# A change to a kernel

A Trainium2 kernel in raw Bass. Each change is traced through the code before it is run; then its result is given, and at the end why.

## The inputs

From the reference program:

~~~python
kernel_name = 'mk_macaron_d1_jaxref_r8_1e8380'
~~~

The reference program's inputs, by name, type and shape:

~~~text
L0_attn_x: float32 [32, 256, 128]
L0_attn_in_w1: float32 [512, 128]
L0_attn_conv_w1: float32 [256, 1, 4]
L0_attn_conv_b1: float32 [256]
L0_attn_xp_w1: float32 [40, 256]
L0_attn_dtp_w1: float32 [256, 8]
L0_attn_dtp_b1: float32 [256]
L0_attn_A_log1: float32 [256, 16]
L0_attn_Dvec1: float32 [256]
L0_attn_out_w1: float32 [128, 256]
L0_attn_in_w2: float32 [512, 128]
L0_attn_conv_w2: float32 [256, 1, 4]
L0_attn_conv_b2: float32 [256]
L0_attn_xp_w2: float32 [40, 256]
L0_attn_dtp_w2: float32 [256, 8]
L0_attn_dtp_b2: float32 [256]
L0_attn_A_log2: float32 [256, 16]
L0_attn_Dvec2: float32 [256]
L0_attn_out_w2: float32 [128, 256]
L0_ffn_gate_w: float32 [8, 128]
L0_ffn_wg: float32 [8, 512, 128]
L0_ffn_wu: float32 [8, 512, 128]
L0_ffn_wd: float32 [8, 128, 512]
~~~

## The kernel

This version passes the check below. Parts that the changes do not touch are left out, as marked.

~~~python
from contextlib import ExitStack
import concourse.bass as bass
from concourse import mybir
F32 = mybir.dt.float32
F32R = mybir.dt.float32r
I32 = mybir.dt.int32
U32 = mybir.dt.uint32
ALU = mybir.AluOpType
ACT = mybir.ActivationFunctionType
AX_X = mybir.AxisListType.X
P = 128
DMA = 16
EPS = 1e-5
DVE_PRE = [f"{s}{r}" for r in (0, 1) for s in ("lo", "delta")]
ACT_PRE = [f"{s}{r}" for r in (0, 1) for s in (
    "xc0_", "xc1_", "z0_", "z1_", "hi", "relu0_", "abs0_", "relu1_", "abs1_", "exp", "ln")]
PE_PRE = [f"{s}{r}" for r in (0, 1) for s in (
    "conv0_", "conv1_", "z0_", "z1_", "xdbl", "dt0_", "dt1_")]
DVE_NORM = ["stats", "aggr"]
ACT_NORM = ["xn", "xnT", "xnTrev"]
DVE_AT = {"gate": 2, "stats": 5, "lo": 8, "size": 12}
POOL_AT = {"rstd": 7, "du": 13}
ACT_AT = {"skip": 2, "silus": 4, "hi": 7, "res": 8, "parts": 10, "ln": 11, "xn": 12, "xnT": 15}
PE_AT = {"conv": 0, "z": 5, "xdbl": 6, "out": 7, "dt": 9, "xt": 13}
SP_AT = {"rows": 9}
EARLY, MIDDLE = 11, 15
NSTATE = 16
POOL_UNITS = (5, 8, 11, 14)
MUL_LEAD, FETCH_C, FETCH_B, DECAY_LEAD, SUM_LAG = 3, 3, 5, 3, 2
ACT_TILES = 2
def pool_before(u, n):
    whole, part = divmod(n, NSTATE)
    return (u + whole) * len(POOL_UNITS) + sum(m < part for m in POOL_UNITS)
def on_pool(n):
    return n % NSTATE in POOL_UNITS
def vector_before(u, n):
    whole, part = divmod(n, NSTATE)
    return (u + whole) * (NSTATE - len(POOL_UNITS)) + sum(m not in POOL_UNITS for m in range(part))
def spread_lead(n):
    return 1 if on_pool(n - 2) else 2
def done(steps, name, turn):
    return turn * len(steps) + steps.index(name) + 1
def wait(eng, sem, value):
    if isinstance(value, int) and value <= 0:
        return
    eng.wait_ge(sem, value)
def macaron_kernel(nc, x, gateT, wgT, wuT, wdT, inT, xpT, dtpT, chan, outT, ident, tri, e_rank,
                   e_reset, tile_rank, dest, pad, out):
    T, D = x.shape
    L = 256
    NT = T // P
    NP = T // (2 * L)
    E = gateT.shape[1]
    I = wgT.shape[1] // E
    IC = I // P
    DI = inT.shape[2] // 2
    C = DI // P
    NS = 16
    RK = dtpT.shape[1]
    KW = 4
    BC = 2 * NS
    LOW = 2 * BC
    ROWS = LOW + BC + RK
    S = 2
    W = S * L
    G = 4
    NG = NT // G
    HT = 2
    TP = HT * P
    TILES = -(-(2 * T + E * (TP - 1)) // TP)
    TILES = -(-TILES // 4) * 4
    assert D == P and C == 2 and I == 512 and W == 512 and NG == NP and NG % 2 == 0
    CONV, CB, DTB, DSK, ALOG = 0, 4, 5, 6, 7
    xn_rows = nc.dram_tensor("token_rows", [T, D], F32, kind="Internal").ap()
    rows = nc.dram_tensor("state_rows", [2, 2 * NS, W], F32, kind="Internal").ap()
    yt = nc.dram_tensor("token_outputs", [2 * T + 4 * TP, D], F32, kind="Internal").ap()
    with ExitStack() as ctx:
        def sb(name, shape, dt=F32):
            return ctx.enter_context(nc.sbuf_tensor(name, shape, dt))
        def sem(name):
            return ctx.enter_context(nc.semaphore(name))
        X = sb("X", [P, NT, D])
# ... lines 83 to 92 left out
        negA = sb("negA", [P, 2, C, NS])
        id_sb = sb("id_sb", [P, P])
        tri_sb = sb("tri_sb", [P, P])
        ones_sb = sb("ones_sb", [P, P])
        half = sb("half", [P, NT])
        dest_sb = sb("dest_sb", [P, NT, 2])
# ... lines 99 to 104 left out
        MV = sb("MV", [P, G, 2])
# ... lines 106 to 122 left out
        R = 4
        CW = C * W
        BUF = R * (3 * CW + W) + 3 * CW
        buf = sb("buf", [P, BUF])
        PARTS = 2 * TP + 2 * TP + 4 * I + 4 * I
        with nc.sbuf_tensor("parts", [P, PARTS], F32R) as parts:
# ... lines 129 to 131 left out
        def carve(at, n):
            return buf[:, at:at + n]
# ... lines 134 to 144 left out
        COLS, NB, POOL_B = TILES * HT, 8, 6
        EP = P // G
# ... lines 147 to 157 left out
        LG = carve(11312, NT * E).rearrange("p (t e) -> p t e", e=E)
        O12 = carve(11824, 2 * E * NT).rearrange("p (k e t) -> p k e t", k=2, e=E)
        MK = carve(12848, E * NT).rearrange("p (e t) -> p e t", e=E)
        CS = carve(13360, E * NT)
        ST = carve(13872, NT * 6).rearrange("p (t k) -> p t k", k=6)
# ... lines 163 to 168 left out
        SLp = carve(11088, 2 * NT).bitcast(I32)
        dA = over[:, 0:R * CW].rearrange("p (b c s t) -> p b c s t", b=R, c=C, s=S)
        hs = carve(0, R * CW).rearrange("p (b w) -> p b w", b=R)
        hC = carve(R * CW, R * CW).rearrange("p (b w) -> p b w", b=R)
        Cs = carve(2 * R * CW, R * W).rearrange("p (b w) -> p b w", b=R)
        rest = R * (2 * CW + W)
        prod = carve(rest, 2 * CW).rearrange("p (b w) -> p b w", b=2)
        Bs = carve(rest + 2 * CW, 2 * W).rearrange("p (b w) -> p b w", b=2)
        tmp = over[:, R * CW:(R + 1) * CW]
        xnT = carve(rest + 3 * CW, 2 * W).rearrange("p (b s t) -> p b s t", b=2, s=S)
        gat = carve(rest + 4 * CW, CW)
        assert rest + 5 * CW + 2 * KW * DI == BUF and 14256 + TILES * E <= BUF - 2 * KW * DI
        tapW = carve(BUF - 2 * KW * DI, 2 * KW * DI).rearrange("p (r j d) -> p r j d", r=2, j=KW)
        tap_diag = carve(BUF - 2 * KW * DI, 2 * KW * DI).rearrange("p (k j d) -> p k j d", k=2 * C, j=KW)
        BCs = [sb(f"BCs{r}", [ROWS, W], F32R) for r in (0, 1)]
        bc_out = sb("bc_out", [BC, W])
        xc = [unit[0], unit[4]]
        zs = [unit[1], unit[5]]
        delta = [unit[2], unit[6]]
        du = [unit[3], unit[7]]
        pairs = [ctx.enter_context(nc.psum_tensor(f"bank{2 * i}_{2 * i + 1}", [P, 1024], F32)) for i in range(4)]
        bank = [pairs[i // 2][:, (i % 2) * 512:(i % 2 + 1) * 512] for i in range(8)]
        B_bank = bank[2:4]
        def decay_bank(n, c):
            return bank[1] if c else B_bank[(vector_before(0, n) - 1) % 2]
        names = """
            fetch_turn rstd_turn out_turn aggr_turn loaded_x0 loaded_x1 loaded_x2 loaded_x3 loaded_s loaded_m
            loaded_w pad_in y_pre0 y_pre1 y_pre2 y_pre3 y_in0 y_in1 y_in2 y_in3 consts xn_stored0 xn_stored1 xn_stored2 xn_stored3 iota_done
            hot_pe hot_part is_col hot_pool hot_act ids_ready
            gate_spread shift_all_done xn_act lT_pe lT_act lback_pe stats_done dve_norm act_norm xt_pre vareps_done rstd_done xn_done xt_done xnT_done
            logit_done logits_act route_dve route_pe route_act xin0 xin1 xin2
            xin3 st0 st1 st2 st3 turned_pe xhi_act xlo_dve whi_act wlo_dve gate_pe up_pe
            silu_act hid_dve down_pe yo_act comb_done comb_first stored diff_done mask_done slots_done
            experts_done expA_done dtp_zeroed diag_ready taps_spread taps_ready parts_ready skip_done gated du_done dve_pre
            act_pre pe_pre vareps_pre rstd_pre shift_pre res_done pe_post negA_done bcB_ready bc_copied bc_stored C_in0 C_in1 C_in2 C_in3 B_in0 B_in1 dA_ready
            dP_ready0 dP_ready1 mul_done pool_mul_done scan_done0 scan_done1 hC_ready y_done""".split()
        s = {n: sem(n) for n in names}
        block = ctx.enter_context(nc.Block())
        @block.sync
        def _(sp):
            for dst, src in [(id_sb[:, :], ident), (tri_sb[:, :], tri), (gate_sb[:, :], gateT),
                             (rank_sb[:, :], e_rank), (er_sb[:, :], e_reset), (tn_sb[:, :], tile_rank),
                             (dest_sb[:, :, :], dest)]:
                sp.dma_start(dst, src).then_inc(s["loaded_s"], DMA)
            for j in range(4):
                t0, t1 = j * NT // 4, (j + 1) * NT // 4
                sp.dma_start(X[:, t0:t1, :], x[t0 * P:t1 * P, :].rearrange("(t p) d -> p t d", p=P)
                             ).then_inc(s[f"loaded_x{j}"], DMA)
            def store_tokens(m, g):
                sp.wait_ge(s["xn_done"], m * NG + g + 1)
                sp.wait_ge(s["xn_act"], m * NG + g + 1)
                sp.dma_start(xn_rows[g * G * P:(g + 1) * G * P, :].rearrange("(t p) d -> p t d", p=P),
                             rowsN[:, g % 4, :, :]).then_inc(s[f"xn_stored{g % 4}"], DMA)
            for g in range(NG):
                store_tokens(0, g)
            sp.wait_ge(s["dtp_zeroed"], 1)
            for dst, src in [(in_sb[:, :, :], inT.rearrange("r p n -> p r n")),
                             (xp_sb[:, :, :, :], xpT.rearrange("r p c n -> p r c n")),
                             (dtp_sb[BC:BC + RK, :, :], dtpT.rearrange("r k n -> k r n")),
                             (dtp_sb[LOW + BC:, :, :], dtpT.rearrange("r k n -> k r n")),
                             (ch[:, :, :, :], chan.rearrange("r p c n -> p r c n")),
                             (out_sb[:, :, :, :], outT.rearrange("r p c n -> p r c n"))]:
                sp.dma_start(dst, src).then_inc(s["loaded_m"], DMA)
            def outputs_there(m):
                for b in range(4):
                    sp.wait_ge(s[f"st{b}"], (m + 1) * TILES // 4 * HT * DMA)
            def y_rows(g):
                return yt[bass.ds(g * (2 * G * P), 2 * G * P), :].rearrange("(t p k) d -> p t k d", p=P, k=2)
            outputs_there(0)
            def load_early(g):
                wait(sp, s["comb_done"], g - 3)
                sp.dma_start(y_pre[:, g % 4, :, :, :], y_rows(g)).then_inc(s[f"y_pre{g % 4}"], DMA)
            for g in range(EARLY):
                load_early(g)
            def store_rows(u, r):
                sp.wait_ge(s["bc_copied"], u + 1)
                sp.dma_start(rows[r, :, :], bc_out[:, :]).then_inc(s["bc_stored"], DMA)
            def fetch_C(u, r, n):
                if n == 0:
                    sp.wait_ge(s["bc_stored"], (u + 1) * DMA)
                    sp.sem_inc(s["fetch_turn"], 1)
                wait(sp, s["hC_ready"], u * NS + n + 1 - R)
                sp.dma_start(Cs[:, n % R, :], rows[r, NS + n:NS + n + 1, :].broadcast_to([P, W])
                             ).then_inc(s[f"C_in{n % R}"], DMA)
            def fetch_B(u, r, n):
                j = POOL_UNITS.index(n)
                wait(sp, s["pool_mul_done"], pool_before(u, n) - 1)
                sp.dma_start(Bs[:, j % 2, :], rows[r, n:n + 1, :].broadcast_to([P, W])
                             ).then_inc(s[f"B_in{j % 2}"], DMA)
            def pair_rows(p, last):
# ... lines 259 to 278 left out
            for p in range(1, NP - 1):
                pair_rows(p, False)
            pair_rows(NP - 1, True)
            sp.wait_ge(s["gated"], 2 * NP)
            sp.dma_start(wg_sb, wgT).then_inc(s["loaded_w"], DMA)
            sp.dma_start(wu_sb, wuT).then_inc(s["loaded_w"], DMA)
# ... lines 285 to 299 left out
        def _(pool):
            pool.memset(ones_sb[:, :], 1.0).then_inc(s["consts"], 1)
            pool.memset(half[:, :], -0.5).then_inc(s["consts"], 1)
            pool.memset(dtp_sb[:, :, :], 0.0).then_inc(s["dtp_zeroed"], 1)
            pool.dma_start(pad_sb[:, :], pad).then_inc(s["pad_in"], DMA)
            def moe(m):
# ... lines 306 to 309 left out
                NBATCH = 2 * NT // NB
                for k in range(NBATCH):
                    pool.wait_ge(s["is_col"], m * NBATCH + k + 1)
                    wait(pool, s["hot_pe"], m * NBATCH + k - 1)
                    pool.tensor_tensor(hot_col[:, k % 2, 0:POOL_B, :], is_col[:, k % 2, 0:POOL_B, :],
                                       dest1[:, k * NB:k * NB + POOL_B].unsqueeze(2).broadcast_to([P, POOL_B, COLS]),
                                       ALU.mult).then_inc(s["hot_pool"], 1)
                def get_tokens(i):
                    wait(pool, s["turned_pe"], m * TILES + i - 3)
                    pool.sem_inc(s["out_turn"], 1)
                    for h in range(HT):
                        pool.indirect_dma_start(
                            out=xin[:, i % 4, h, :], out_offset=None, in_=xn_rows[:, :],
                            in_offset=bass.IndirectOffsetOnAxis(ap=slot_token[:, i * HT + h:i * HT + h + 1], axis=0)
                        ).then_inc(s[f"xin{i % 4}"], DMA)
                def put_outputs(i):
                    pool.wait_ge(s["yo_act"], m * TILES + i + 1)
                    pool.sem_inc(s["out_turn"], 1)
                    for h in range(HT):
                        pool.indirect_dma_start(
                            out=yt[:, :], out_offset=bass.IndirectOffsetOnAxis(
                                ap=slot_out[:, i * HT + h:i * HT + h + 1], axis=0),
                            in_=yo[:, i % 4, h, :], in_offset=None).then_inc(s[f"st{i % 4}"], DMA)
# ... lines 333 to 342 left out
            def rstd(p):
                pool.wait_ge(s["dve_norm"], done(DVE_NORM, "aggr", p))
                pool.sem_inc(s["rstd_turn"], 1)
                pool.tensor_scalar(ve[:, G:2 * G], MV[:, :, 0], -1.0, None, ALU.mult)
                pool.tensor_scalar(ve[:, 0:G], MV[:, :, 1], EPS, None, ALU.add).then_inc(s["vareps_pre"], 1)
                pool.wait_ge(s["vareps_pre"], p + 1)
                pool.tensor_tensor(rs[:, 0:G], ve[:, 0:G], half[:, 0:G], ALU.pow).then_inc(s["rstd_pre"], 1)
                pool.wait_ge(s["rstd_pre"], p + 1)
                pool.tensor_tensor(shift[:, :], ve[:, G:2 * G], rs[:, 0:G], ALU.mult).then_inc(s["shift_pre"], 1)
            def product(p, r, n):
# ... lines 353 to 358 left out
                else:
                    wait(pool, s["scan_done1"], (u - 1) * NS + POOL_UNITS[j - 2] + 1)
                pool.wait_ge(s["du_done"], u + 1)
                pool.tensor_tensor(prod[:, j % 2, :].rearrange("p (c w) -> p c w", c=C),
                                   du[r].rearrange("p (c w) -> p c w", c=C),
                                   Bs[:, j % 2, :].unsqueeze(1).broadcast_to([P, C, W]),
                                   ALU.mult).then_inc(s["pool_mul_done"], 1)
            def times_C(p, r, n):
                u = p * 2 + r
                N = u * NS + n
                b = n % R
                pool.wait_ge(s["scan_done1"], N + 1)
                pool.wait_ge(s[f"C_in{b}"], (u * (NS // R) + n // R + 1) * DMA)
                wait(pool, s["y_done"], N + 1 - R)
                pool.tensor_tensor(hC[:, b, :].rearrange("p (c w) -> p c w", c=C),
                                   hs[:, b, :].rearrange("p (c w) -> p c w", c=C),
                                   Cs[:, b, :].unsqueeze(1).broadcast_to([P, C, W]),
                                   ALU.mult).then_inc(s["hC_ready"], 1)
            def pair(p, first, last):
                for r in range(2):
                    for n in range(NS):
                        times_C(p, r, n)
                        if n + MUL_LEAD < NS and on_pool(n + MUL_LEAD):
                            product(p, r, n + MUL_LEAD)
                        if r == 0 and not last and n == POOL_AT["rstd"]:
                            rstd(p + 1)
                        if n == POOL_AT["du"] and not (last and r == 1):
                            size_times_input(p + r, 1 - r)
            def size_times_input(p, r):
                pool.wait_ge(s["dve_pre"], done(DVE_PRE, f"delta{r}", p))
                pool.tensor_tensor(du[r], delta[r], xc[r], ALU.mult).then_inc(s["du_done"], 1)
            rstd(0)
            size_times_input(0, 0)
# ... lines 392 to 397 left out
        def _(dve):
            V = nc.vector
            seq = [0]
            def chain(ins, name="route_dve", count=0):
                if name == "route_dve":
                    seq[0] += 1
                    count = seq[0]
                ins.then_inc(s[name], 1)
                dve.wait_ge(s[name], count)
# ... lines 407 to 411 left out
            def moe(m):
# ... lines 413 to 418 left out
                def stats(g):
                    for t in range(G):
                        ins = V.bn_stats(ST[:, bass.ds(g * G + t, 1), :], X[:, bass.ds(g * G + t, 1), :])
                    ins.then_inc(s["stats_done"], 1)
# ... lines 423 to 438 left out
                def normalise(g, rows):
                    for t in range(ACT_TILES, G):
                        ins = V.tensor_scalar(rows[:, t:t + 1, :], X[:, bass.ds(g * G + t, 1), :],
                                              mean[:, bass.ds(g * G + t, 1)], rs[:, bass.ds(g * G + t, 1)],
                                              ALU.subtract, ALU.mult)
                    return ins
                def normalise_for_logits(g):
                    wait(dve, s["xt_done"], m * NG + g - 3)
                    wait(dve, s[f"xn_stored{g % 4}"], (m * NG + g) // 4 * DMA)
                    normalise(g, rowsN[:, g % 4, :, :]).then_inc(s["xn_done"], 1)
# ... lines 449 to 510 left out
                NBATCH = 2 * NT // NB
# ... lines 512 to 525 left out
                chain(V.tensor_scalar(te[:, :], tef[:, :], float(E - 1), None, ALU.min), "experts_done", m + 1)
# ... lines 527 to 534 left out
                def low_x(i, b):
                    dve.wait_ge(s["xhi_act"], m * TILES + i + 1)
                    wait(dve, s["up_pe"], 2 * (m * TILES + i) - 2)
                    V.tensor_tensor(x_lo[:, b, :], bank[6][:, 0:TP], x_hi[:, b, :].bitcast(F32),
                                    ALU.subtract).then_inc(s["xlo_dve"], 1)
                def expert_of(i):
                    return dve.value_load(te[0:1, bass.ds(i, 1)], min_val=0, max_val=E - 1)
                def low_w(i, q, e):
                    dve.wait_ge(s["whi_act"], m * TILES + i + 1)
                    wait(dve, s["up_pe"], 2 * (m * TILES + i) - 2)
                    for k, w in ((0, wg_sb), (1, wu_sb)):
                        V.tensor_tensor(w_lo[:, q % 2, k * I:(k + 1) * I], w[:, bass.ds(e * I, I)],
                                        w_hi[:, q % 2, k * I:(k + 1) * I].bitcast(F32), ALU.subtract)
                    wait(dve, s["down_pe"], m * TILES + i - 3)
                    V.tensor_copy(wd_e[:, q, :].rearrange("p (c d) -> p c d", d=D),
                                  wd_sb[:, bass.ds(e * IC, IC), :]).then_inc(s["wlo_dve"], 1)
                def hidden(i, b, h):
                    H = 2 * (m * TILES + i) + h
                    dve.wait_ge(s["silu_act"], H + 1)
                    dve.wait_ge(s["up_pe"], H + 1)
                    wait(dve, s["down_pe"], m * TILES + i - 1)
                    V.tensor_tensor(hid[:, b, h * 2 * TP:(h + 1) * 2 * TP], sg[:, h, :], bank[2 + h][:, :],
                                    ALU.mult).then_inc(s["hid_dve"], 1)
                def four(k):
                    for q in range(4):
                        i = k * 4 + q
                        more = not (isinstance(i, int) and i == TILES - 1)
                        if more:
                            e = expert_of(i + 1)
                            low_x(i + 1, (q + 1) % 2)
                        if more:
                            low_w(i + 1, (q + 1) % 4, e)
                        hidden(i, q % 2, 0)
                        hidden(i, q % 2, 1)
# ... lines 569 to 575 left out
            def combine(m, g, rows):
                for k in range(2):
                    for t in range(G):
                        xt = X[:, bass.ds(g * G + t, 1), :].rearrange("p t d -> p (t d)")
                        ins = V.scalar_tensor_tensor(out=xt, in0=rows[:, t, k, :], scalar=wt[:, k, bass.ds(g * G + t, 1)],
                                                     in1=xt, op0=ALU.mult, op1=ALU.add)
                    ins.then_inc(s["comb_done" if k else "comb_first"], 1)
                    if k == 0:
                        dve.wait_ge(s["comb_first"], m * NG + g + 1)
            moe(0)
            def combine_early(g):
                dve.wait_ge(s[f"y_pre{g % 4}"], (g // 4 + 1) * DMA)
                combine(0, g, y_pre[:, g % 4, :, :, :])
            dve.wait_ge(s["loaded_m"], 6 * DMA)
            for r in range(2):
                for c in range(C):
                    ins = V.tensor_tensor(tap_diag[:, r * C + c, :, :],
                                          id_sb[:, :].unsqueeze(1).broadcast_to([P, KW, P]),
                                          ch[:, r, c, CONV:CONV + KW].unsqueeze(2).broadcast_to([P, KW, P]), ALU.mult)
            ins.then_inc(s["diag_ready"], 1)
            dve.wait_ge(s["taps_spread"], 2 * C)
            for r in range(2):
                for c in range(C):
                    cols = slice(c * P, (c + 1) * P)
                    ins = V.tensor_tensor(tapW[:, r, :, cols], bank[r * C + c].rearrange("p (j d) -> p j d", j=KW),
                                          in_sb[:, r, cols].unsqueeze(1).broadcast_to([P, KW, P]), ALU.mult)
            ins.then_inc(s["taps_ready"], 1)
            dve.wait_ge(s["expA_done"], 1)
            V.tensor_scalar(negA[:, :, :, :], negA[:, :, :, :], -1.0, None, ALU.mult).then_inc(s["negA_done"], 1)
            chain(V.tensor_copy(dtp_parts[0][:, :, :], dtp_sb[:, :, :]))
            V.tensor_tensor(dtp_parts[1][:, :, :], dtp_sb[:, :, :], dtp_parts[0][:, :, :].bitcast(F32),
                            ALU.subtract).then_inc(s["parts_ready"], 1)
            for b in range(4):
                dve.wait_ge(s[f"st{b}"], TILES // 4 * HT * DMA)
            chain(V.memset(dA[:, :, :, :, 0:1], 0.0))
            def layernorm(p):
                wait(dve, s["act_norm"], done(ACT_NORM, "xn", p - 1))
                dve.wait_ge(s["comb_done"], p + 1)
                dve.sem_inc(s["aggr_turn"], 1)
                for t in range(G):
                    ins = V.bn_stats(st[:, t, :], X[:, bass.ds(p * G + t, 1), :])
                ins.then_inc(s["dve_norm"], 1)
                dve.wait_ge(s["dve_norm"], done(DVE_NORM, "stats", p))
                dve.sem_inc(s["aggr_turn"], 1)
                for t in range(G):
                    ins = V.bn_aggr(MV[:, t, :], st[:, t, :])
                ins.then_inc(s["dve_norm"], 1)
            def split_lo(p, r):
                dve.wait_ge(s["act_pre"], done(ACT_PRE, f"hi{r}", p))
                V.tensor_tensor(BCs[r][LOW:ROWS, :], bank[6][LOW:ROWS, :], BCs[r][LOW:ROWS, :].bitcast(F32),
                                ALU.subtract).then_inc(s["dve_pre"], 1)
            def step_size(p, r):
                dve.wait_ge(s["act_pre"], done(ACT_PRE, f"ln{r}", p))
                V.tensor_tensor(delta[r], delta[r], pairs[3][:, :], ALU.add).then_inc(s["dve_pre"], 1)
            def gate(u, r):
                dve.wait_ge(s["y_done"], (u + 1) * NS)
                wait(dve, s["pe_post"], u)
                for c in range(C):
                    ins = V.tensor_tensor(gat[:, c * W:(c + 1) * W], bank[4 + c], zs[r][:, c * W:(c + 1) * W], ALU.mult)
                ins.then_inc(s["gated"], 1)
            def product(p, r, n):
                u = p * 2 + r
                N = u * NS + n
                if n == 0:
                    dve.wait_ge(s["du_done"], u + 1)
                dve.wait_ge(s["bcB_ready"], vector_before(u, n) + 1)
                for c in range(C):
                    wait(dve, s[f"scan_done{c}"], N)
                    V.tensor_tensor(bank[c], du[r][:, c * W:(c + 1) * W], B_bank[vector_before(0, n) % 2], ALU.mult).then_inc(s["mul_done"], 1)
            def scan(p, r, n):
                u = p * 2 + r
                N = u * NS + n
# ... lines 648 to 700 left out
            product(0, 0, 0)
            pair(0, True, False)
            for p in range(1, NP - 1):
                pair(p, False, False)
            pair(NP - 1, False, True)
            gate(2 * NP - 1, 1)
            dve.wait_ge(s["hC_ready"], 2 * NP * NS)
            dve.wait_ge(s["res_done"], 2 * NP - 1)
            moe(1)
            def combine_group(g, b, k):
                dve.wait_ge(s[f"y_in{b}"], (k + 1) * DMA)
                combine(1, g, y_in[:, b, :, :, :])
# ... lines 713 to 716 left out
        def _(act):
            A = nc.scalar
            def moe(m):
                def evacuate(g):
                    act.wait_ge(s["xt_done"], m * NG + g + 1)
                    wait(act, s["lT_pe"], m * NG + g - 1)
                    A.activation(xnTr[:, g % 2, :], bank[g % 2], ACT.Copy).then_inc(s["xnT_done"], 1)
                def normalise_rows(g):
                    act.wait_ge(s["shift_all_done"], m * 4 + g // (NG // 4) + 1)
                    wait(act, s["xt_done"], m * NG + g - 3)
                    wait(act, s[f"xn_stored{g % 4}"], (m * NG + g) // 4 * DMA)
                    for t in range(ACT_TILES):
                        at = g * G + t
                        ins = A.activation(rowsN[:, g % 4, t, :], X[:, at, :], ACT.Identity,
                                           bias=shift_all[:, at:at + 1], scale=rs[:, at:at + 1])
                    ins.then_inc(s["xn_act"], 1)
                def copy_logitsT(q):
                    act.wait_ge(s["lT_pe"], (m * 4 + q + 1) * G)
                    wait(act, s["lback_pe"], m * 4 + q - 1)
                    A.activation(logitsT[:, q % 2, :], bank[4 + q % 2], ACT.Copy).then_inc(s["lT_act"], 1)
                def copy_logits(q):
                    act.wait_ge(s["lback_pe"], m * 4 + q + 1)
                    A.activation(LG[:, q * 4 * G:(q + 1) * 4 * G, :].rearrange("p (j t) e -> p j t e", j=4),
                                 bank[6].rearrange("p (t j e) -> p j t e", t=G, j=4)[:, :, :, 0:E],
                                 ACT.Copy).then_inc(s["logits_act"], 1)
# ... lines 742 to 760 left out
                NBATCH = 2 * NT // NB
                for k in range(NBATCH):
# ... lines 763 to 767 left out
                    ins.then_inc(s["hot_act"], 1)
                act.wait_ge(s["experts_done"], m + 1)
                def high_x(i, b):
                    act.wait_ge(s["turned_pe"], m * TILES + i + 1)
                    wait(act, s["up_pe"], 2 * (m * TILES + i) - 2)
                    A.activation(x_hi[:, b, :], bank[6][:, 0:TP], ACT.Copy).then_inc(s["xhi_act"], 1)
                def expert_of(i):
                    return act.value_load(te[0:1, bass.ds(i, 1)], min_val=0, max_val=E - 1)
                def high_w(i, b, e):
                    wait(act, s["up_pe"], 2 * (m * TILES + i) - 2)
                    wait(act, s["wlo_dve"], m * TILES + i - 1)
                    for k, w in ((0, wg_sb), (1, wu_sb)):
                        ins = A.activation(w_hi[:, b, k * I:(k + 1) * I], w[:, bass.ds(e * I, I)], ACT.Copy)
                    ins.then_inc(s["whi_act"], 1)
                def silu(i, h):
                    H = 2 * (m * TILES + i) + h
                    act.wait_ge(s["gate_pe"], H + 1)
                    wait(act, s["hid_dve"], H - 1)
                    A.activation(sg[:, h, :], bank[h][:, :], ACT.Silu).then_inc(s["silu_act"], 1)
                def copy_out(i, q, k):
                    act.wait_ge(s["down_pe"], m * TILES + i + 1)
                    wait(act, s[f"st{q}"], (m * (TILES // 4) + k) * HT * DMA)
                    A.activation(yo[:, q, :, :], bank[7][:, 0:HT * D].rearrange("p (h d) -> p h d", h=HT),
                                 ACT.Copy).then_inc(s["yo_act"], 1)
                def four(k):
                    for q in range(4):
                        i = k * 4 + q
                        more = not (isinstance(i, int) and i == TILES - 1)
                        if more:
                            e = expert_of(i + 1)
                            high_x(i + 1, (q + 1) % 2)
                            high_w(i + 1, (q + 1) % 2, e)
                        silu(i, 0)
                        if not (isinstance(i, int) and i == 0):
                            copy_out(i - 1, (q - 1) % 4, k if q else k - 1)
                        silu(i, 1)
                act.wait_ge(s["loaded_w"], (3 + 3 * m) * DMA)
                high_x(0, 0)
                high_w(0, 0, expert_of(0))
                four(0)
                with act.Fori(1, TILES // 4 - 1) as k:
                    four(k)
                four(TILES // 4 - 1)
                copy_out(TILES - 1, 3, TILES // 4 - 1)
            moe(0)
            act.wait_ge(s["loaded_m"], 6 * DMA)
            A.activation(negA[:, :, :, :], ch[:, :, :, ALOG:ALOG + NS], ACT.Exp).then_inc(s["expA_done"], 1)
            act.wait_ge(s["negA_done"], 1)
            def step(ins):
                ins.then_inc(s["act_pre"], 1)
            def normalise(p):
                act.wait_ge(s["shift_pre"], p + 1)
                wait(act, s["xt_pre"], p)
                for t in range(G):
                    ins = A.activation(xn4[:, t, :], X[:, bass.ds(p * G + t, 1), :].rearrange("p t d -> p (t d)"),
                                       ACT.Identity, bias=shift[:, t:t + 1], scale=rs[:, t:t + 1])
                ins.then_inc(s["act_norm"], 1)
            def skip(u, r):
                wait(act, s["gated"], u)
                act.wait_ge(s["act_pre"], done(ACT_PRE, f"xc1_{r}", u // 2))
                for c in range(C):
                    ins = A.activation(bank[4 + c], xc[r][:, c * W:(c + 1) * W], ACT.Copy,
                                       scale=ch[:, r, c, DSK:DSK + 1])
                ins.then_inc(s["skip_done"], 1)
            def normT(p):
                act.wait_ge(s["xt_pre"], p + 1)
                wait(act, s["pe_pre"], done(PE_PRE, "z1_1", p - 1))
                src = bank[7].rearrange("p (s t) -> p s t", s=S)
                A.activation(xnT[:, 0, :, :], src, ACT.Copy).then_inc(s["act_norm"], 1)
                A.activation(xnT[:, 1, :, ::-1], src, ACT.Copy).then_inc(s["act_norm"], 1)
            def silus(p, r):
                for c in range(C):
                    act.wait_ge(s["pe_pre"], done(PE_PRE, f"conv{c}_{r}", p))
                    step(A.activation(xc[r][:, c * W:(c + 1) * W], bank[6 + c], ACT.Silu, bias=ch[:, r, c, CB:CB + 1]))
                if not isinstance(p, int) or 2 * p + r >= 2:
                    act.wait_ge(s["gated"], 2 * p + r - 1)
                for c in range(C):
                    act.wait_ge(s["pe_pre"], done(PE_PRE, f"z{c}_{r}", p))
                    step(A.activation(zs[r][:, c * W:(c + 1) * W], bank[6 + c], ACT.Silu))
                A.preload_act_table_set("natural_log_exp_and_others")
            def split_hi(p, r):
                act.wait_ge(s["pe_pre"], done(PE_PRE, f"xdbl{r}", p))
                step(A.activation(BCs[r][:, :], bank[6][0:ROWS, :], ACT.Copy))
                wait(act, s["bc_stored"], (p * 2 + r) * DMA)
                A.activation(bc_out[:, :], bank[6][0:BC, :], ACT.Copy).then_inc(s["bc_copied"], 1)
            def softplus_parts(p, r):
                for c, bk in ((0, bank[6]), (1, bank[7])):
                    act.wait_ge(s["pe_pre"], done(PE_PRE, f"dt{c}_{r}", p))
                    step(A.activation(delta[r][:, c * W:(c + 1) * W], bk[:, :], ACT.Relu,
                                      bias=ch[:, r, c, DTB:DTB + 1]))
                    step(A.activation(tmp[:, c * W:(c + 1) * W], bk[:, :], ACT.Abs,
                                      bias=ch[:, r, c, DTB:DTB + 1]))
            def log1pexp(p, r):
                act.wait_ge(s["act_pre"], done(ACT_PRE, f"abs1_{r}", p))
                step(A.activation(tmp, tmp, ACT.Exp, scale=-1.0))
                act.wait_ge(s["act_pre"], done(ACT_PRE, f"exp{r}", p))
                step(A.activation(pairs[3][:, :], tmp, ACT.Ln, bias=1.0))
            def residual(u, p):
                act.wait_ge(s["pe_post"], u + 1)
                A.activation(X[:, p * G:(p + 1) * G, :], bank[7].rearrange("p (t d) -> p t d", t=G),
                             ACT.Copy).then_inc(s["res_done"], 1)
            def decay(p, r, n):
                u = p * 2 + r
                wait(act, s["scan_done1"], u * NS + n + 1 - R)
                if n == 0:
                    act.wait_ge(s["dve_pre"], done(DVE_PRE, f"delta{r}", p))
                for c in range(C):
                    ins = A.activation(dA[:, n % R, c, :, 1:],
                                       delta[r][:, c * W:(c + 1) * W].rearrange("p (s t) -> p s t", s=S)[:, :, 1:],
                                       ACT.Exp, scale=negA[:, r, c, n:n + 1])
                ins.then_inc(s["dA_ready"], 1)
            def decay_to_bank(p, r, n):
                u = p * 2 + r
                for c in range(C):
                    if c:
                        act.wait_ge(s["scan_done1"], u * NS + n)
                    else:
                        act.wait_ge(s["mul_done"], 2 * vector_before(u, n))
                    A.activation(decay_bank(n, c), delta[r][:, c * W:(c + 1) * W], ACT.Exp,
                                 scale=negA[:, r, c, n:n + 1]).then_inc(s[f"dP_ready{c}"], 1)
# ... lines 888 to 924 left out
            for n in range(DECAY_LEAD):
                decay(0, 0, n)
            pair(0, True, False)
            for p in range(1, NP - 1):
                pair(p, False, False)
            pair(NP - 1, False, True)
            residual(2 * NP - 1, NP - 1)
            act.wait_ge(s["res_done"], 2 * NP)
            moe(1)
        @block.tensor
        def _(pe):
            M = nc.tensor
            pe.wait_ge(s["loaded_s"], 7 * DMA)
            pe.wait_ge(s["consts"], 2)
            def moe(m):
                def turn(g):
                    pe.wait_ge(s["xn_done"], m * NG + g + 1)
                    pe.wait_ge(s["xn_act"], m * NG + g + 1)
                    wait(pe, s["xnT_done"], m * NG + g - 1)
                    for t in range(G):
                        ins = M.transpose(bank[g % 2][:, t * P:(t + 1) * P], rowsN[:, g % 4, t, :], id_sb[:, :])
                    ins.then_inc(s["xt_done"], 1)
                def logits(g):
                    q, j = g // 4, g % 4
                    pe.wait_ge(s["xnT_done"], m * NG + g + 1)
                    if j == 0:
                        wait(pe, s["lT_act"], m * 4 + q - 1)
                    M.matmul(bank[4 + q % 2], gate_pad[:, j, :], xnTr[:, g % 2, :],
                             start=(j == 0), stop=(j == 3)).then_inc(s["lT_pe"], 1)
                def turn_logits(q):
                    pe.wait_ge(s["lT_act"], m * 4 + q + 1)
                    wait(pe, s["logits_act"], m * 4 + q)
                    for t in range(G):
                        ins = M.transpose(bank[6][:, t * P:(t + 1) * P], logitsT[:, q % 2, t * P:(t + 1) * P], id_sb[:, :])
                    ins.then_inc(s["lback_pe"], 1)
                pe.wait_ge(s["gate_spread"], m + 1)
# ... lines 961 to 968 left out
                pe.wait_ge(s["logits_act"], (m + 1) * 4)
                M.matmul(bank[5][:, 0:P], ones_sb[:, :], tri_sb[:, :], start=True, stop=True)
                M.matmul(bank[5][:, P:COLS], ones_sb[:, :], tri_sb[:, 0:COLS - P], start=True, stop=False)
                M.matmul(bank[5][:, P:COLS], ones_sb[:, :], ones_sb[:, 0:COLS - P], start=False,
                         stop=True).then_inc(s["iota_done"], 1)
                pe.wait_ge(s["mask_done"], m + 1)
                flat = MK[:, :, :].rearrange("p e t -> p (e t)")
                M.matmul(bank[6][:, 0:E * NT], tri_sb[:, :], flat, start=True, stop=True).then_inc(s["route_pe"], 1)
                M.matmul(bank[7][:, 0:E * NT], ones_sb[:, :], flat, start=True, stop=True).then_inc(s["route_pe"], 1)
                NBATCH = 2 * NT // NB
                for k in range(NBATCH):
# ... lines 980 to 985 left out
                    ins.then_inc(s["hot_pe"], 1)
                pe.wait_ge(s["experts_done"], m + 1)
                pe.wait_ge(s["loaded_w"], (3 + 3 * m) * DMA)
                def turn_slots(i, q, k):
                    pe.wait_ge(s[f"xin{q}"], (m * (TILES // 4) + k + 1) * HT * DMA)
                    wait(pe, s["xlo_dve"], m * TILES + i)
                    for h in range(HT):
                        ins = M.transpose(bank[6][:, h * P:(h + 1) * P], xin[:, q, h, 0:D], id_sb[:, :])
                    ins.then_inc(s["turned_pe"], 1)
                def product(bk, b, at):
                    for c in range(2):
                        cols = slice(at + c * P, at + (c + 1) * P)
                        for j, (w, xx) in enumerate(((w_hi, x_hi), (w_hi, x_lo), (w_lo, x_hi))):
                            ins = M.matmul(bk[:, c * TP:(c + 1) * TP], w[:, b, cols],
                                           xx[:, b, :], start=(j == 0), stop=(j == 2))
                    return ins
                def gate(i, b, h):
                    H = 2 * (m * TILES + i) + h
                    if h == 0:
                        pe.wait_ge(s["xlo_dve"], m * TILES + i + 1)
                        pe.wait_ge(s["wlo_dve"], m * TILES + i + 1)
                    wait(pe, s["silu_act"], H - 1)
                    product(bank[h], b, h * 2 * P).then_inc(s["gate_pe"], 1)
                def up(i, b, h):
                    wait(pe, s["hid_dve"], 2 * (m * TILES + i) + h - 1)
                    product(bank[2 + h], b, I + h * 2 * P).then_inc(s["up_pe"], 1)
                def down(i, b, q):
                    pe.wait_ge(s["hid_dve"], 2 * (m * TILES + i) + 2)
                    wait(pe, s["yo_act"], m * TILES + i)
                    for h in range(HT):
                        for c in range(IC):
                            ins = M.matmul(bank[7][:, h * D:(h + 1) * D],
                                           hid[:, b, c * TP + h * P:c * TP + (h + 1) * P],
                                           wd_e[:, q, c * D:(c + 1) * D], start=(c == 0), stop=(c == IC - 1))
                    ins.then_inc(s["down_pe"], 1)
                def four(k):
                    for q in range(4):
                        i = k * 4 + q
                        if not (isinstance(i, int) and i == TILES - 1):
                            turn_slots(i + 1, (q + 1) % 4, k + 1 if q == 3 else k)
                        gate(i, q % 2, 0)
                        up(i, q % 2, 0)
                        if not (isinstance(i, int) and i == 0):
                            down(i - 1, (q - 1) % 2, (q - 1) % 4)
                        gate(i, q % 2, 1)
                        up(i, q % 2, 1)
# ... lines 1032 to 1040 left out
            def turn_norm(p):
                pe.wait_ge(s["act_norm"], done(ACT_NORM, "xn", p))
                if not (isinstance(p, int) and p == 0):
                    pe.wait_ge(s["dve_pre"], done(DVE_PRE, "delta1", p - 1))
                for t in range(G):
                    ins = M.transpose(bank[7][:, t * P:(t + 1) * P], xn4[:, t, :], id_sb[:, :])
                ins.then_inc(s["xt_pre"], 1)
            def convolve(p, r, c, half):
                if half == 0:
                    pe.wait_ge(s["act_norm"], done(ACT_NORM, "xnTrev", p))
                    if r == 1:
                        pe.wait_ge(s["dve_pre"], done(DVE_PRE, "delta0", p))
                    elif not (isinstance(p, int) and p == 0):
                        pe.wait_ge(s["dve_pre"], done(DVE_PRE, "delta1", p - 1))
                acc = bank[6 + c].rearrange("p (s t) -> p s t", s=S)
                for j in (2 * half, 2 * half + 1):
                    ins = M.matmul(acc[:, :, j:], tapW[:, r, KW - 1 - j, c * P:(c + 1) * P], xnT[:, r, :, 0:L - j],
                                   start=(j == 0), stop=(j == KW - 1), skip_group_check=True)
                if half == 1:
                    ins.then_inc(s["pe_pre"], 1)
            def project_z(p, r):
                for c in range(C):
                    pe.wait_ge(s["act_pre"], done(ACT_PRE, f"xc{c}_{r}", p))
                    M.matmul(bank[6 + c], in_sb[:, r, DI + c * P:DI + (c + 1) * P],
                             xnT[:, r, :, :].rearrange("p s t -> p (s t)"),
                             start=True, stop=True).then_inc(s["pe_pre"], 1)
            def project_x(p, r):
                pe.wait_ge(s["act_pre"], done(ACT_PRE, f"z0_{r}", p))
                for c in range(C):
                    ins = M.matmul(bank[6][0:ROWS, :], xp_sb[:, r, c, :], xc[r][:, c * W:(c + 1) * W],
                                   start=(c == 0), stop=(c == C - 1))
                ins.then_inc(s["pe_pre"], 1)
            def project_dt(p, r):
                pe.wait_ge(s["dve_pre"], done(DVE_PRE, f"lo{r}", p))
                pe.wait_ge(s["bc_copied"], p * 2 + r + 1)
                pe.wait_ge(s["act_pre"], done(ACT_PRE, f"z1_{r}", p))
                wait(pe, s["res_done"], 2 * p + r - 1)
                for c, bk in ((0, bank[6]), (1, bank[7])):
                    for k in range(2):
                        ins = M.matmul(bk[:, :], dtp_parts[k][:, r, c * P:(c + 1) * P], BCs[r][:, :],
                                       start=(k == 0), stop=(k == 1))
                    ins.then_inc(s["pe_pre"], 1)
            def project_out(u, r, after):
                pe.wait_ge(s["gated"], u + 1)
                wait(pe, s["res_done"], u)
                after()
                for t in range(G):
                    for c in range(C):
                        M.matmul(bank[7][:, t * D:(t + 1) * D], gat[:, c * W + t * P:c * W + (t + 1) * P],
                                 out_sb[:, r, c, :], start=(c == 0), stop=False)
                    ins = M.matmul(bank[7][:, t * D:(t + 1) * D], id_sb[:, :], X[:, (u // 2) * G + t, :],
                                   start=False, stop=True)
                ins.then_inc(s["pe_post"], 1)
            def spread(p, r, n):
                turn = vector_before(p * 2 + r, n)
                if n == 0:
                    pe.wait_ge(s["dve_pre"], done(DVE_PRE, f"lo{r}", p))
                wait(pe, s["mul_done"], 2 * (turn - 1))
                if on_pool(n - 2):
                    wait(pe, s["scan_done0"], (p * 2 + r) * NS + n - 1)
                M.matmul(B_bank[vector_before(0, n) % 2], sel[:, n:n + 1].broadcast_to([ROWS, P]), BCs[r][:, :],
                         start=True, stop=True).then_inc(s["bcB_ready"], 1)
            def sum_states(p, r, n):
                N = p * 2 * NS + r * NS + n
                if n == 0:
                    pe.wait_ge(s["skip_done"], p * 2 + r + 1)
                pe.wait_ge(s["hC_ready"], N + 1)
                for c in range(C):
                    ins = M.matmul(bank[4 + c], id_sb[:, :], hC[:, n % R, c * W:(c + 1) * W],
                                   start=False, stop=(n == NS - 1), skip_group_check=True)
                ins.then_inc(s["y_done"], 1)
            def sums(p, r, n, first):
                if n >= SUM_LAG:
                    sum_states(p, r, n - SUM_LAG)
                elif not (first and r == 0):
                    sum_states(p if r else p - 1, 1 - r, n - SUM_LAG + NS)
            def pair(p, first, last):
                for r in range(2):
                    u = p * 2 + r
                    pv, rv = (p, 1) if r == 0 else (p + 1, 0)
                    prep = not (last and r == 1)
                    for n in range(NS):
                        for m in (n + 1, n + 2):
                            if not on_pool(m) and m - spread_lead(m) == n:
                                if m < NS:
                                    spread(p, r, m)
                                elif prep:
                                    spread(pv, rv, m - NS)
                        if n != SUM_LAG:
                            sums(p, r, n, first)
                        if prep:
                            if 0 <= n - PE_AT["conv"] < 2 * C:
                                convolve(pv, rv, (n - PE_AT["conv"]) // 2, (n - PE_AT["conv"]) % 2)
                            if n == PE_AT["z"]:
                                project_z(pv, rv)
                            if n == PE_AT["xdbl"]:
                                project_x(pv, rv)
                            if n == PE_AT["dt"]:
                                project_dt(pv, rv)
                        if n == PE_AT["out"] and not (first and r == 0):
                            project_out(u - 1, 1 - r, lambda: pe.wait_ge(
                                s["act_pre"], done(ACT_PRE, f"z1_{rv}", pv)) if prep else None)
                        if n == PE_AT["xt"] and r == 0 and not last:
                            turn_norm(p + 1)
                        if n == SUM_LAG:
                            sums(p, r, n, first)
            pe.wait_ge(s["diag_ready"], 1)
            for k in range(2 * C):
                M.matmul(bank[k], ones_sb[:, :], tap_diag[:, k, :, :].rearrange("p j d -> p (j d)"),
                         start=True, stop=True).then_inc(s["taps_spread"], 1)
            pe.wait_ge(s["taps_ready"], 1)
            turn_norm(0)
            for k in range(2 * C):
                convolve(0, 0, k // 2, k % 2)
            project_z(0, 0)
            project_x(0, 0)
            pe.wait_ge(s["parts_ready"], 1)
            project_dt(0, 0)
            for n in range(2):
                spread(0, 0, n)
            pair(0, True, False)
            for p in range(1, NP - 1):
                pair(p, False, False)
            pair(NP - 1, False, True)
            for n in range(NS - SUM_LAG, NS):
                sum_states(NP - 1, 1, n)
            project_out(2 * NP - 1, 1, lambda: pe.wait_ge(
                s["res_done"], 2 * NP - 1))
            pe.wait_ge(s["res_done"], 2 * NP)
            moe(1)
def kernel(**inputs):
    import numpy as np
    import concourse.bacc as bacc
    from concourse.bass_utils import run_bass_kernel_spmd
    a = {k.removeprefix("L0_"): np.asarray(v) for k, v in inputs.items()}
    x = a["attn_x"]
    T, D = x.shape[0] * x.shape[1], x.shape[2]
    wg, wu, wd = a["ffn_wg"], a["ffn_wu"], a["ffn_wd"]
    E, I, _ = wg.shape
    NT, IC = T // P, I // P
    NS, RK = a["attn_A_log1"].shape[1], a["attn_dtp_w1"].shape[1]
    DI = a["attn_A_log1"].shape[0]
    C = DI // P
    def chunks(v):
        return v.reshape(C, P, -1).transpose(1, 0, 2)
    def both(f):
        return np.ascontiguousarray(np.stack([f(1), f(2)]))
    def rows_twice(w):
        one = np.concatenate([w[RK:], w[:RK]], 0)
        gap = np.zeros((4 * NS - len(one), w.shape[1]), w.dtype)
        return np.concatenate([one, gap, one], 0)
# ... lines 1192 to 1194 left out
    arrays = {
# ... lines 1196 to 1210 left out
        "e_rank": np.tile(np.arange(E, 0, -1, dtype=np.float32), (P, 1)),
# ... lines 1212 to 1218 left out
    for name, v in arrays.items():
        v = np.ascontiguousarray(v)
        launch[name] = v
        args.append(nc.dram_tensor(name, v.shape, mybir.dt.from_np(v.dtype), kind="ExternalInput").ap())
    out = nc.dram_tensor("out", (T, D), F32, kind="ExternalOutput").ap()
# ... lines 1224 to 1227 left out
~~~

## The check

Each version is built for the chip and then run in the instruction-level simulator with its race detector on. The run must end, and the outputs must be finite and agree with the reference within bounds. A version can fail by a data race, a semaphore race, a deadlock, NaN or inf, wrong values, a read of memory that it has not written, or a refusal by the build. The simulator fills memory that was never written with NaN and refuses most reads of bytes that still belong to an earlier tile. The race detector takes semaphore waits and drains, with what follows from them, as order. Queue order serves between TensorE's matmuls and transposes, except in the row-tile case below; on another engine it does not order a compute instruction's write after an earlier compute instruction's read, whatever the distance. It also counts as data races, when nothing orders them, two engines on one PSUM bank and 32-partition quadrant, reads included; two matmuls from different row tiles of one tiling mode into one bank and quadrant; and two Pool instructions in which different Q7 cores both read or both write the same 16 partitions, the cores being counted from each operand's start partition. A wait on an engine's compute instruction covers its earlier compute instructions. Most reads of SBUF or PSUM bytes last written under another tensor's name are refused, padding included.

## Change 1, to the kernel above

~~~diff
--- before.py
+++ after.py
@@ -199,7 +199,7 @@
             logit_done logits_act route_dve route_pe route_act xin0 xin1 xin2
             xin3 st0 st1 st2 st3 turned_pe xhi_act xlo_dve whi_act wlo_dve gate_pe up_pe
             silu_act hid_dve down_pe yo_act comb_done comb_first stored diff_done mask_done slots_done
-            experts_done expA_done dtp_zeroed diag_ready taps_spread taps_ready parts_ready skip_done gated du_done dve_pre
+            experts_done expA_done dtp_zeroed diag_ready taps_spread taps_ready parts_ready skip_done y_opened gated du_done dve_pre
             act_pre pe_pre vareps_pre rstd_pre shift_pre res_done pe_post negA_done bcB_ready bc_copied bc_stored C_in0 C_in1 C_in2 C_in3 B_in0 B_in1 dA_ready
             dP_ready0 dP_ready1 mul_done pool_mul_done scan_done0 scan_done1 hC_ready y_done""".split()
         s = {n: sem(n) for n in names}
@@ -823,6 +823,8 @@
                                        ACT.Identity, bias=shift[:, t:t + 1], scale=rs[:, t:t + 1])
                 ins.then_inc(s["act_norm"], 1)
             def skip(u, r):
+                if isinstance(u, int) and u == 0:
+                    act.wait_ge(s["y_opened"], C)
                 wait(act, s["gated"], u)
                 act.wait_ge(s["act_pre"], done(ACT_PRE, f"xc1_{r}", u // 2))
                 for c in range(C):
@@ -1148,6 +1150,9 @@
             for k in range(2 * C):
                 M.matmul(bank[k], ones_sb[:, :], tap_diag[:, k, :, :].rearrange("p j d -> p (j d)"),
                          start=True, stop=True).then_inc(s["taps_spread"], 1)
+            for c in range(C):
+                M.matmul(bank[4 + c], ones_sb[:, :], tap_diag[:, c, :, :].rearrange("p j d -> p (j d)"),
+                         start=True, stop=True).then_inc(s["y_opened"], 1)
             pe.wait_ge(s["taps_ready"], 1)
             turn_norm(0)
             for k in range(2 * C):
~~~

### Trace

1. The hunks, in order.
   - Names: a semaphore `y_opened` is added.
   - `skip` on ScalarE: for `u == 0`, a wait `y_opened >= C` (2) before the writes of banks 4 and 5.
   - TensorE, after the four `taps_spread` matmuls: two matmuls into `bank[4]` and `bank[5]`, reading `ones_sb` and `tap_diag[:, c, :, :]` for c = 0, 1, each incrementing `y_opened`. They stand before the `taps_ready` wait.

2. Name and count. `s = {n: sem(n) for n in names}` creates the semaphore. The list holds under the 256 hardware semaphores on the core, of which some are reserved. TensorE increments it twice in total, and ScalarE waits for 2 once. No clear and no second source exists in the printed lines, so the wait has one meaning.

3. Could the new wait hang? The increments follow `pe.wait_ge(s["diag_ready"], 1)`. DVE gives `diag_ready` after `moe(0)` and `loaded_m`, and nothing there depends on `skip(0, 0)`. `skip(0, 0)` itself needs `xc1_0`, which needs `conv1_0`, issued later on TensorE than the new matmuls. The wait is satisfiable. The calls of `skip` lie in left-out lines (pair); that changes nothing in this ordering.

4. Operand legality. The output is [P, 512] fp32, 2 KiB, one bank. `tap_diag[:, c]` flattened is j·d = 4·128 = 512 columns, and `ones_sb` is [P, P]. The four matmuls above have the same form into banks 0 to 3, and `start=True` needs no earlier contents.

5. Do the new matmuls collide with earlier users of banks 4 and 5? In `moe(0)` ScalarE reads them in `copy_logitsT`. TensorE later waits on `lT_act` and on `silu_act`, whose increments come after those reads. DVE reads inside moe are partly left out, but `diag_ready` is a later DVE instruction and covers its earlier ones. The printed lines close this.

6. Accumulation state. `start=True` clears the bank's bits and sets them on all 512 columns across all four quadrants. ScalarE then writes the skip term, which does not change the bits. `sum_states` uses `start=False` and adds onto it. The seed survives, so the ones-times-diagonal product left in the bank is overwritten by `skip` before any reader. The values intended are sound, and `y_opened` orders TensorE's writes before ScalarE's.

7. Who else touches the source `tap_diag`? Both views are carved at the same place:
   `tapW = carve(BUF - 2 * KW * DI, 2 * KW * DI)` and `tap_diag = carve(BUF - 2 * KW * DI, 2 * KW * DI)`.
   With KW = 4 and DI = 256, each covers 2048 fp32 columns. `tap_diag[:, 0]` is offsets 0 to 511 and `tap_diag[:, 1]` is 512 to 1023. `tapW[:, 0, j, 0:128]` is offsets 256j to 256j+127, so j = 0, 1 fall in the first and j = 2, 3 in the second. The c = 1 write takes the other halves of the same 1024 columns.

8. What holds DVE's writes to `tapW` back? The line is `dve.wait_ge(s["taps_spread"], 2 * C)`, which is 4. The increments run 1, 2, 3, 4 over k = 0..3, the last by the matmul into `bank[3]`. The new matmuls come after it and raise only `y_opened`. At `taps_spread == 4`, DVE may begin the r = 0, c = 0 multiply into offsets 0..127, 256..383, 512..639 and 768..895. The new c = 0 and c = 1 matmuls read those offsets.

9. Does another edge order them? DVE does not wait on `y_opened` anywhere in the diff, and its next TensorE dependence comes after these writes. The other direction, `pe.wait_ge(s["taps_ready"], 1)`, stands after the new matmuls. A wait on the fourth matmul covers only earlier TensorE instructions. The r = 0 writes therefore have no order against the new reads: a read by TensorE against a write by DVE on shared SBUF bytes. The r = 1 writes lie at 1024 and above and do not overlap.

10. Consequence for values. The data read would be either the diagonal or finite tap weights, and the bank is overwritten by `skip`, so the output would probably be right. The conflict is still two unordered accesses to the same memory.

11. Forecast. The new semaphore, the wait in `skip` and banks 4 and 5 hold. The fault is the write of `tapW` by DVE over `tap_diag`, released by `taps_spread` at 4 while the two added matmuls may still read it. No wait closes it on any schedule, so a data race is the expected first failure.

Verdict before the run: it fails with a data race (chance of passing: 4 in 100).

### Result

The version failed with a data race.

~~~text
RaceCondition: Single-core race (core 0)
WRITE(buf) without proper synchronization with prior op READ(buf) which is PE instruction #2682, but this WRITE is only synchronized with PE instructions through #2681.
Prior Instruction I-20176 :  PE Matmult out=[dt.float32@bank4_5_set:[[1024, 128], [1, 512]]] in=[dt.float32@buf_set+15360:[[17408, 128], [1, 512]], dt.float32@ones_sb_set:[[128, 128], [1, 128]]] start_tensor_calc=True stop_tensor_calc=True tile_size=(128, 128) tile_position=(0, 0)  update:S[y_opened]++1
Current Instruction I-7841 : DVE TensorTensor wait:S[taps_spread]>=4 out=[dt.float32@buf_set+15360:[[17408, 128], [256, 4], [1, 128]]] in=[dt.float32@bank0_1_set:[[1024, 128], [1, 512]], dt.float32@in_sb_set:[[1024, 128], [0, 4], [1, 128]]] op=AluOpType.mult 
~~~

## Trying a fix

Step 8 found it: PE instruction #2682 is the first added matmul, and the `taps_spread` wait covers only #2681. Both accesses start at `buf` offset 15360. DVE must wait for both `y_opened` increments before any `tapW` write; r = 1 writes follow.

~~~diff
--- before.py
+++ after.py
@@ -595,4 +595,5 @@
             ins.then_inc(s["diag_ready"], 1)
             dve.wait_ge(s["taps_spread"], 2 * C)
+            dve.wait_ge(s["y_opened"], C)
             for r in range(2):
                 for c in range(C):
~~~

`y_opened` at 2 means that both added matmuls have finished reading `tap_diag`, so every `tapW` write follows them. The increments follow the four `taps_spread` matmuls with no wait between, and DVE has already passed `taps_spread` at 4 before this wait, so no cycle arises. The total stays 2 and both waiters want 2. The remaining risk is an access to banks 4 and 5 in left-out lines, which is likely covered by the later waits in `moe(0)`. That weighs little. Chance of passing: 93 in 100.

The patched version passed the check.

The pass confirms that the `y_opened` wait on DVE orders the added reads before the `tapW` writes; it does not confirm a chip run, which was not made. The patch cures the fault and gives up the overlap of DVE's multiplies with those matmuls, also for r = 1, whose writes miss their sources. "DVE must wait" is too strong: the added matmuls could stand before the four counted ones. The forecast's "likely covered" guessed at left-out lines.

## Why change 1 failed

The deciding rule comes from the message and the check's text: a wait on a TensorE compute instruction covers its compute instructions up to the one that raised the awaited value, and none after it. Before the change, the four counted matmuls held every read of `tap_diag`, so waiting for 4 was enough.

The overlap can occur on a chip too, since TensorE and DVE run independently. By the code its outputs would still be right: `skip` rewrites banks 4 and 5 before any printed read. Not run.

The trace in hindsight. The cause was reached. Steps 7 and 8 decided it: the shared carve, and a wait for 4 that stops at the matmul into `bank[3]`. Step 5 holds, though it names only the printed reads: some users of banks 4 and 5 inside `moe`, such as whoever reads the iota product in `bank[5]`, are not printed. By their place, ScalarE's left-out lines in `moe` stand before its `silu` calls, whose increments TensorE waits for, and DVE's stand before `diag_ready`. The patched version keeps both added matmuls, their destination banks and the `skip` wait and passes, so in the simulator the bank question of step 5 and the hang question of step 3 are settled. The trace named no second fault, and the run showed none.

To carry over. When matmuls are added after the one that releases another engine, check whether that engine then writes, under any name or view, bytes the added ones read, or touches what they write. The old wait does not cover them, and their own new semaphore holds that engine back only if it waits on it, directly or through another wait that follows from it.
